# Moving the layer-1 key and value projections of the context from the late setup pieces into the first score phase, with PSUM banks, ScalarE evacuation and schedule tables adjusted

A Trainium2 kernel in raw Bass, reviewed for correctness before it was run.

## The reference

~~~python
import numpy as np
import jax
import jax.numpy as jnp
def _softmax(x, axis=-1):
    return jax.nn.softmax(x, axis=axis)
def _gelu(x):
    return jax.nn.gelu(x, approximate=True)
def _silu(x):
    return jax.nn.silu(x)
def _sigmoid(x):
    return jax.nn.sigmoid(x)
def _layernorm(x, axis=-1, eps=1e-05):
    m = jnp.mean(x, axis=axis, keepdims=True)
    v = jnp.var(x, axis=axis, keepdims=True)
    return (x - m) / jnp.sqrt(v + eps)
def _scatter_add(tgt, idx, src, axis=0):
    return tgt.at[idx].add(src)
def _segment_sum(src, seg, n):
    return jax.ops.segment_sum(src, seg, n)
kernel_name = 'mk_xattn_seq_d2_seqx_r4_09ae41'
def setup_inputs(seed: int=0):
    np.random.seed(seed)
    _w = jnp.asarray
    def _rec_inputs():
        import jax
        import jax.numpy as jnp
        _rk = jax.random.key(seed)
        x = 7.22e-05 + 1 * jax.random.normal(jax.random.fold_in(_rk, 1), (2, 1024, 256), jnp.float32)
        _lenS = 1024 - jax.random.randint(jax.random.fold_in(_rk, 7), (2,), 0, max(1, 1024 // 4) + 1, jnp.int32)
        _lenS2 = 77 - jax.random.randint(jax.random.fold_in(_rk, 8), (2,), 0, max(1, 77 // 4) + 1, jnp.int32)
        _ctx_1024P = jax.random.normal(jax.random.fold_in(_rk, 11), (2, 16, 256), jnp.float32)
        _ctx_1024c = jax.random.dirichlet(jax.random.fold_in(_rk, 511), 0.3 * jnp.ones((16,), jnp.float32), (2, 77))
        _ctx_1024t = jnp.einsum('bsk,bkd->bsd', _ctx_1024c, _ctx_1024P)
        _ctx_1024t = _ctx_1024t * jax.lax.rsqrt(jnp.mean(jnp.square(_ctx_1024t)) + 1e-12) * 0.953939
        ctx_1024 = 0.00208318 + 0.999174 * (_ctx_1024t + 0.3 * jax.random.normal(jax.random.fold_in(_rk, 611), (2, 77, 256), jnp.float32))
        return (x, ctx_1024)
    x, ctx_1024 = _rec_inputs()
    def _L0_xattn_setup():
        import jax, jax.numpy as jnp
        import numpy as np
        from functools import partial
        HEADS = 16
        DIM_HEAD = 64
        SCALE = DIM_HEAD ** (-0.5)
        MAX_ALLOWABLE = 256 * 256 * 8
        EPS = 1e-05
        def ln32(x, scale, bias):
            x32 = x.astype(jnp.float32)
            mean = jnp.mean(x32, axis=-1, keepdims=True)
            var = jnp.mean(jnp.square(x32 - mean), axis=-1, keepdims=True)
            y = (x32 - mean) * jax.lax.rsqrt(var + EPS) * scale.astype(jnp.float32) + bias.astype(jnp.float32)
            return y.astype(x.dtype)
        def heads_to_batch(t):
            b, s, d = t.shape
            return t.reshape(b, s, HEADS, d // HEADS).transpose(0, 2, 1, 3).reshape(b * HEADS, s, d // HEADS)
        def batch_to_heads(t):
            bh, s, dh = t.shape
            return t.reshape(bh // HEADS, HEADS, s, dh).transpose(0, 2, 1, 3).reshape(bh // HEADS, s, dh * HEADS)
        def _max_pow2(n):
            i = 1
            while n % 2 == 0:
                i *= 2
                n //= 2
            return i
        def sdpa(q, k, v):
            scores = jnp.einsum('bid,bjd->bij', q, k) * SCALE
            probs = jax.nn.softmax(scores, axis=2)
            return jnp.einsum('bij,bjd->bid', probs, v)
        def lowmem_attention(q, k, v):
            dimprod = q.shape[0] * q.shape[1] * k.shape[1]
            true_divisor = dimprod / MAX_ALLOWABLE
            if true_divisor < 1:
                n_splits = 1
            elif true_divisor >= q.shape[0]:
                n_splits = q.shape[0]
            else:
                nearest_pow2 = 2 ** np.round(np.log2(true_divisor))
                n_splits = int(min(_max_pow2(q.shape[0]), nearest_pow2))
            nq, nk, nv = [h.reshape(n_splits, h.shape[0] // n_splits, h.shape[-2], h.shape[-1]) for h in (q, k, v)]
            outs = jax.lax.scan(lambda c, a: (None, sdpa(*a)), None, (nq, nk, nv))[1]
            return outs.reshape(-1, outs.shape[-2], outs.shape[-1])
        def attention(x, ctx, Wq, Wkv, Wo, bo):
            q = x @ Wq
            k, v = jnp.split(ctx @ Wkv, 2, axis=-1)
            out = lowmem_attention(heads_to_batch(q), heads_to_batch(k), heads_to_batch(v))
            return batch_to_heads(out) @ Wo + bo
        def geglu_ff(x, Wff1, bff1, Wff2, bff2):
            h = x @ Wff1 + bff1
            lin, gelu = jnp.split(h, 2, axis=-1)
            h = lin * (gelu * jax.nn.sigmoid(1.702 * gelu))
            return h @ Wff2 + bff2
        key = jax.random.key(seed)
        ks = jax.random.split(key, 12)
        B, S, D, CTX = (4, 512, 256, 77)
        s = 0.02
        return {'hidden_states': jax.random.normal(ks[0], (B, S, D), jnp.float32), 'context': jax.random.normal(ks[1], (B, CTX, D), jnp.float32), 'Wq1': jax.random.normal(ks[2], (D, D), jnp.float32) * s, 'Wkv1': jax.random.normal(ks[3], (D, 2 * D), jnp.float32) * s, 'Wo1': jax.random.normal(ks[4], (D, D), jnp.float32) * s, 'bo1': jnp.zeros((D,), jnp.float32), 'Wq2': jax.random.normal(ks[5], (D, D), jnp.float32) * s, 'Wkv2': jax.random.normal(ks[6], (D, 2 * D), jnp.float32) * s, 'Wo2': jax.random.normal(ks[7], (D, D), jnp.float32) * s, 'bo2': jnp.zeros((D,), jnp.float32), 'Wff1': jax.random.normal(ks[8], (D, 8 * D), jnp.float32) * s, 'bff1': jnp.zeros((8 * D,), jnp.float32), 'Wff2': jax.random.normal(ks[9], (4 * D, D), jnp.float32) * s, 'bff2': jnp.zeros((D,), jnp.float32), 'ln1_s': jnp.ones((D,), jnp.float32), 'ln1_b': jnp.zeros((D,), jnp.float32), 'ln2_s': jnp.ones((D,), jnp.float32), 'ln2_b': jnp.zeros((D,), jnp.float32), 'ln3_s': jnp.ones((D,), jnp.float32), 'ln3_b': jnp.zeros((D,), jnp.float32)}
    _L0_xattn_all = _L0_xattn_setup()
    _L0_xattn_in = {k: v for k, v in _L0_xattn_all.items() if k in ('Wq1', 'Wkv1', 'Wo1', 'bo1', 'Wq2', 'Wkv2', 'Wo2', 'bo2', 'Wff1', 'bff1', 'Wff2', 'bff2', 'ln1_s', 'ln1_b', 'ln2_s', 'ln2_b', 'ln3_s', 'ln3_b')}
    del _L0_xattn_all
    def _L1_xattn_setup():
        import jax, jax.numpy as jnp
        import numpy as np
        H = 256
        EPS = 1e-08
        def rms_norm(x, w):
            rms = jax.lax.rsqrt(jnp.mean(x * x, axis=-1, keepdims=True) + EPS)
            return w * (x * rms)
        key = jax.random.key(seed)
        ks = jax.random.split(key, 12)
        B, S = (8, 512)
        scale = 1.0 / np.sqrt(H)
        return {'q': jax.random.normal(ks[0], (B, S, H), jnp.float32), 'k': jax.random.normal(ks[1], (B, S, H), jnp.float32), 'v': jax.random.normal(ks[2], (B, S, H), jnp.float32), 'Wq': jax.random.normal(ks[3], (H, H), jnp.float32) * scale, 'bq': jnp.zeros((H,), jnp.float32), 'Wk': jax.random.normal(ks[4], (H, H), jnp.float32) * scale, 'bk': jnp.zeros((H,), jnp.float32), 'Wv': jax.random.normal(ks[5], (H, H), jnp.float32) * scale, 'bv': jnp.zeros((H,), jnp.float32), 'Wfc': jax.random.normal(ks[6], (H, H), jnp.float32) * scale, 'bfc': jnp.zeros((H,), jnp.float32), 'norm_w': jnp.ones((H,), jnp.float32)}
    _L1_xattn_all = _L1_xattn_setup()
    _L1_xattn_in = {k: v for k, v in _L1_xattn_all.items() if k in ('Wq', 'bq', 'Wk', 'bk', 'Wv', 'bv', 'Wfc', 'bfc', 'norm_w')}
    del _L1_xattn_all
    return {'x': x, 'ctx_1024': ctx_1024, 'L0_xattn_Wq1': _L0_xattn_in['Wq1'], 'L0_xattn_Wkv1': _L0_xattn_in['Wkv1'], 'L0_xattn_Wo1': _L0_xattn_in['Wo1'], 'L0_xattn_bo1': _L0_xattn_in['bo1'], 'L0_xattn_Wq2': _L0_xattn_in['Wq2'], 'L0_xattn_Wkv2': _L0_xattn_in['Wkv2'], 'L0_xattn_Wo2': _L0_xattn_in['Wo2'], 'L0_xattn_bo2': _L0_xattn_in['bo2'], 'L0_xattn_Wff1': _L0_xattn_in['Wff1'], 'L0_xattn_bff1': _L0_xattn_in['bff1'], 'L0_xattn_Wff2': _L0_xattn_in['Wff2'], 'L0_xattn_bff2': _L0_xattn_in['bff2'], 'L0_xattn_ln1_s': _L0_xattn_in['ln1_s'], 'L0_xattn_ln1_b': _L0_xattn_in['ln1_b'], 'L0_xattn_ln2_s': _L0_xattn_in['ln2_s'], 'L0_xattn_ln2_b': _L0_xattn_in['ln2_b'], 'L0_xattn_ln3_s': _L0_xattn_in['ln3_s'], 'L0_xattn_ln3_b': _L0_xattn_in['ln3_b'], 'L1_xattn_Wq': _L1_xattn_in['Wq'], 'L1_xattn_bq': _L1_xattn_in['bq'], 'L1_xattn_Wk': _L1_xattn_in['Wk'], 'L1_xattn_bk': _L1_xattn_in['bk'], 'L1_xattn_Wv': _L1_xattn_in['Wv'], 'L1_xattn_bv': _L1_xattn_in['bv'], 'L1_xattn_Wfc': _L1_xattn_in['Wfc'], 'L1_xattn_bfc': _L1_xattn_in['bfc'], 'L1_xattn_norm_w': _L1_xattn_in['norm_w']}
def reference(x, ctx_1024, L0_xattn_Wq1, L0_xattn_Wkv1, L0_xattn_Wo1, L0_xattn_bo1, L0_xattn_Wq2, L0_xattn_Wkv2, L0_xattn_Wo2, L0_xattn_bo2, L0_xattn_Wff1, L0_xattn_bff1, L0_xattn_Wff2, L0_xattn_bff2, L0_xattn_ln1_s, L0_xattn_ln1_b, L0_xattn_ln2_s, L0_xattn_ln2_b, L0_xattn_ln3_s, L0_xattn_ln3_b, L1_xattn_Wq, L1_xattn_bq, L1_xattn_Wk, L1_xattn_bk, L1_xattn_Wv, L1_xattn_bv, L1_xattn_Wfc, L1_xattn_bfc, L1_xattn_norm_w):
    import jax
    import jax.numpy as jnp
    def _L0_xattn_ref(hidden_states, context, Wq1, Wkv1, Wo1, bo1, Wq2, Wkv2, Wo2, bo2, Wff1, bff1, Wff2, bff2, ln1_s, ln1_b, ln2_s, ln2_b, ln3_s, ln3_b):
        import jax, jax.numpy as jnp
        import numpy as np
        from functools import partial
        HEADS = 16
        DIM_HEAD = 64
        SCALE = DIM_HEAD ** (-0.5)
        MAX_ALLOWABLE = 256 * 256 * 8
        EPS = 1e-05
        def ln32(x, scale, bias):
            x32 = x.astype(jnp.float32)
            mean = jnp.mean(x32, axis=-1, keepdims=True)
            var = jnp.mean(jnp.square(x32 - mean), axis=-1, keepdims=True)
            y = (x32 - mean) * jax.lax.rsqrt(var + EPS) * scale.astype(jnp.float32) + bias.astype(jnp.float32)
            return y.astype(x.dtype)
        def heads_to_batch(t):
            b, s, d = t.shape
            return t.reshape(b, s, HEADS, d // HEADS).transpose(0, 2, 1, 3).reshape(b * HEADS, s, d // HEADS)
        def batch_to_heads(t):
            bh, s, dh = t.shape
            return t.reshape(bh // HEADS, HEADS, s, dh).transpose(0, 2, 1, 3).reshape(bh // HEADS, s, dh * HEADS)
        def _max_pow2(n):
            i = 1
            while n % 2 == 0:
                i *= 2
                n //= 2
            return i
        def sdpa(q, k, v):
            scores = jnp.einsum('bid,bjd->bij', q, k) * SCALE
            probs = jax.nn.softmax(scores, axis=2)
            return jnp.einsum('bij,bjd->bid', probs, v)
        def lowmem_attention(q, k, v):
            dimprod = q.shape[0] * q.shape[1] * k.shape[1]
            true_divisor = dimprod / MAX_ALLOWABLE
            if true_divisor < 1:
                n_splits = 1
            elif true_divisor >= q.shape[0]:
                n_splits = q.shape[0]
            else:
                nearest_pow2 = 2 ** np.round(np.log2(true_divisor))
                n_splits = int(min(_max_pow2(q.shape[0]), nearest_pow2))
            nq, nk, nv = [h.reshape(n_splits, h.shape[0] // n_splits, h.shape[-2], h.shape[-1]) for h in (q, k, v)]
            outs = jax.lax.scan(lambda c, a: (None, sdpa(*a)), None, (nq, nk, nv))[1]
            return outs.reshape(-1, outs.shape[-2], outs.shape[-1])
        def attention(x, ctx, Wq, Wkv, Wo, bo):
            q = x @ Wq
            k, v = jnp.split(ctx @ Wkv, 2, axis=-1)
            out = lowmem_attention(heads_to_batch(q), heads_to_batch(k), heads_to_batch(v))
            return batch_to_heads(out) @ Wo + bo
        def geglu_ff(x, Wff1, bff1, Wff2, bff2):
            h = x @ Wff1 + bff1
            lin, gelu = jnp.split(h, 2, axis=-1)
            h = lin * (gelu * jax.nn.sigmoid(1.702 * gelu))
            return h @ Wff2 + bff2
        x = hidden_states
        x = attention(ln32(x, ln1_s, ln1_b), ln32(x, ln1_s, ln1_b), Wq1, Wkv1, Wo1, bo1) + x
        x = attention(ln32(x, ln2_s, ln2_b), context, Wq2, Wkv2, Wo2, bo2) + x
        x = geglu_ff(ln32(x, ln3_s, ln3_b), Wff1, bff1, Wff2, bff2) + x
        return x
    def _L1_xattn_ref(q, k, v, Wq, bq, Wk, bk, Wv, bv, Wfc, bfc, norm_w):
        import jax, jax.numpy as jnp
        import numpy as np
        H = 256
        EPS = 1e-08
        def rms_norm(x, w):
            rms = jax.lax.rsqrt(jnp.mean(x * x, axis=-1, keepdims=True) + EPS)
            return w * (x * rms)
        Q = jnp.einsum('bsh,oh->bso', q, Wq) + bq
        K = jnp.einsum('bsh,oh->bso', k, Wk) + bk
        V = jnp.einsum('bsh,oh->bso', v, Wv) + bv
        scores = jnp.einsum('bqh,bkh->bqk', Q, K) / jnp.sqrt(jnp.float32(H))
        attn = jax.nn.softmax(scores, axis=-1)
        attn_out = jnp.einsum('bqk,bkh->bqh', attn, V)
        out = jnp.einsum('bsh,oh->bso', attn_out, Wfc) + bfc
        return rms_norm(out + q, norm_w)
    x = _L0_xattn_ref(x, ctx_1024, L0_xattn_Wq1, L0_xattn_Wkv1, L0_xattn_Wo1, L0_xattn_bo1, L0_xattn_Wq2, L0_xattn_Wkv2, L0_xattn_Wo2, L0_xattn_bo2, L0_xattn_Wff1, L0_xattn_bff1, L0_xattn_Wff2, L0_xattn_bff2, L0_xattn_ln1_s, L0_xattn_ln1_b, L0_xattn_ln2_s, L0_xattn_ln2_b, L0_xattn_ln3_s, L0_xattn_ln3_b)
    x = _L1_xattn_ref(x, ctx_1024, ctx_1024, L1_xattn_Wq, L1_xattn_bq, L1_xattn_Wk, L1_xattn_bk, L1_xattn_Wv, L1_xattn_bv, L1_xattn_Wfc, L1_xattn_bfc, L1_xattn_norm_w)
    return x
_drawn_inputs = setup_inputs
def setup_inputs(seed=0):
    import zlib
    import numpy as np
    out = dict(_drawn_inputs(seed))
    spreads = {'L0_xattn_bo1': (0.0, 0.425),
     'L0_xattn_bo2': (0.0, 0.398),
     'L0_xattn_bff1': (0.0, 0.525),
     'L0_xattn_bff2': (0.0, 0.334),
     'L0_xattn_ln1_s': (1.0, 0.6),
     'L0_xattn_ln1_b': (0.0, 0.8),
     'L0_xattn_ln2_s': (1.0, 0.6),
     'L0_xattn_ln2_b': (0.0, 2.0),
     'L0_xattn_ln3_s': (1.0, 0.6),
     'L0_xattn_ln3_b': (0.0, 2.0),
     'L1_xattn_bq': (0.0, 1.452),
     'L1_xattn_bk': (0.0, 2.0),
     'L1_xattn_bv': (0.0, 0.411),
     'L1_xattn_bfc': (0.0, 0.41),
     'L1_xattn_norm_w': (1.0, 0.2)}
    factors = {'L0_xattn_Wq1': 8.0,
     'L0_xattn_Wkv1': 5.247,
     'L0_xattn_Wo1': 5.506,
     'L0_xattn_Wq2': 64.0,
     'L0_xattn_Wkv2': 5.093,
     'L0_xattn_Wo2': 5.126}
    for name, (base, spread) in spreads.items():
        noise = np.random.default_rng([zlib.crc32(name.encode()), seed]).standard_normal(out[name].shape)
        drawn = base * np.exp(spread * noise) if base else spread * noise
        out[name] = jnp.asarray(drawn.astype(out[name].dtype))
    for name, factor in factors.items():
        out[name] = (out[name] * factor).astype(out[name].dtype)
    return out
~~~

## The kernel before

This version passed the check below.

Parts that the change does not touch are left out, as marked.

~~~python
from contextlib import ExitStack
import numpy as np
import concourse.bass as bass
from concourse import mybir
F32 = mybir.dt.float32
F32R = mybir.dt.float32r
F16 = mybir.dt.float16
BF16 = mybir.dt.bfloat16
I32 = mybir.dt.int32
ACT = mybir.ActivationFunctionType
ALU = mybir.AluOpType
AX = mybir.AxisListType
P = 128
B, S, D = 2, 1024, 256
T = B * S
NC = D // P
TILES = T // P
BLK = 512
BLOCKS = T // BLK
TPB = BLK // P
H, DH = 16, 16
HG = 4
GROUPS = B * H // HG
GPB = GROUPS // B
KC = S // P
CTX = 77
CTXP = 96
CTXE = CTX + 1
F = 4 * D
FC = F // P
TILE_ROWS, HT = 64, 2
HP = HG // HT
PARTS = 2
RING = 8
RING_2 = 6
HID_RING = 4
FF_LAG = 3
ROWS = 3 * DH
MROW = ROWS
KROWS = ROWS + PARTS
M_UNIT = 2.0 ** -15
BOUND_BITS = 202
SLOTS = 4
SCALE = 64 ** -0.5
L1_SCALE = 1.0 / 16.0
LN_EPS = 1e-5
RMS_EPS = 1e-8
Q_RUNS = ((0, 2), (2, 1))
K_RUNS = ((0, 1), (1, 2))
RUNS = HT * len(Q_RUNS)
HEADS = (0, 2, 1, 3)
COL_LN = 0
COL_FF = 12
COL_BQ, COL_BK, COL_BV = 28, 30, 32
N_COLS = 34
ROW_BO1, ROW_BO2, ROW_BFF2, ROW_W, ROW_BFC = range(5)
def build(nc, a):
    with ExitStack() as ctx:
        ends, sizes = {}, {}
        def sb(name, shape, dt=F32):
            t = ctx.enter_context(nc.sbuf_tensor(name, shape, dt))
# ... lines 62 to 66 left out
        def sem(name):
            return ctx.enter_context(nc.semaphore(name))
        def scratch(name, shape, dt):
            return nc.dram_tensor(name, shape, dt).ap()
# ... lines 71 to 130 left out
        unfit = sb("unfit", [P, 2])
        kT, vT, g1, cb = (sb(n, [P, NC, B * CTX]) for n in ("kT", "vT", "g1", "cb"))
        vw = sb("vw", [P, B, D])
        s1 = probs[:, :, :, :].rearrange("p a b c -> p (a b c)")[:, 0:BLOCKS * TPB * CTX].rearrange(
# ... lines 135 to 138 left out
        ps = ctx.enter_context(nc.psum_tensor("ps", [P, 8, BLK], F32))
        ST, PV, MISC = 4, 6, 7
        ST_RING = (4, 5, 7)
        CHAIN = 2
        x_in = [sem(f"x_in{i}") for i in range(BLOCKS)]
        w_in = {n: sem(f"{n}_in") for n in ("cols", "rows", "wqkv1", "wo1", "w2", "wo2", "wff", "wl1", "ctx", "k2")}
        k_in = [sem(f"k_in{i}") for i in range(SLOTS)]
        q_in = [[sem(f"q_in{h}{i}") for i in range(SLOTS)] for h in range(2)]
# ... lines 147 to 161 left out
        v_full, v_done = sem("v_full"), sem("v_done")
        su_full, su_done = sem("su_full"), sem("su_done")
        w1_hi, w1_lo, w2_split, x_hi_done, x_lo_done, hid_hi_done, hid_lo_done = (
            sem(n) for n in ("w1_hi", "w1_lo", "w2_split", "x_hi_done", "x_lo_done", "hid_hi_done", "hid_lo_done"))
# ... lines 166 to 176 left out
        IDENTS_SET, V_PADS_SET, MASK_SET, EARLY_SET, CONSTS = 5, 7, 8, 10, 17
        block = ctx.enter_context(nc.Block())
        LN1, ATT1, LN2, ATT2, LN3, X3 = range(6)
        LAST = GROUPS - 1
# ... lines 181 to 183 left out
        def rows_of(tile, n):
            return slice(TILE_ROWS * tile, TILE_ROWS * tile + n)
        def max_rows(tile):
            return slice(TILE_ROWS * tile + MROW, TILE_ROWS * tile + KROWS)
        TURNS = [(LN1, blk) for blk in range(BLOCKS)]
        TURNS += [(phase, 2 * b + i) for att, ln in ((ATT1, LN2), (ATT2, LN3)) for b in range(B)
                  for phase in (att, ln) for i in range(2)]
        TURNS += [(X3, blk) for blk in range(BLOCKS)]
        def turn_bank(phase, blk, c):
            if phase == LN1:
                return 2 * (blk % 2) + c
            return c if (phase, blk) == (ATT1, BLOCKS - 1) else CHAIN + c
        def out_bank(k):
            return CHAIN + k % 2 if k < 2 * TILES else WIDE[k % TPB]
        def proj_bank(u):
            return (4 if u < PROJ_2 else CHAIN) + u % 2
        def part(u):
            return part_1[:, u % RING, :, 0:width(u)] if u < PROJ_2 else part_2[:, (u - PROJ_2) % RING_2, :, :]
        def stored(u):
            return part_out[u % RING] if u < PROJ_2 else part2_out[(u - PROJ_2) % RING_2]
        CHAIN_1, CHAIN_2 = 17, 12
        TAIL = (1, 1, 1, 1, 1, 2, 1, 2, 1, 2, 2, 2)
        AHEAD, FIRST_S2 = 6, (0, 1, 0, 1, 0, 1, 0, 1) + (0,) * 8
        UNITS = 8
        def pieces(G, n):
            if G < len(PIECES_1):
                return PIECES_1[G][n]
            return PIECES_2[G - GROUPS // 2][n] if G >= GROUPS // 2 else 0
        PIECES_1 = ((1, 0, 1, 0, 1, 0, 1, 0), (1, 0, 1, 0, 1, 0, 0, 0))
        PIECES_2 = ((0, 0, 0, 0, 0, 0, 0, 1), (1, 0, 1, 0, 1, 0, 1, 0), (1, 0, 1, 0, 1, 0, 1, 0), (1, 0, 1, 0, 1, 0, 0, 0))
        SETUP_UNITS = ((2, 1), (2, 3), (2, 5), (3, 0), (3, 2), (3, 4), (3, 6), (4, 1), (4, 3))
        FF_PIECES = (1, 2, 2, 2, 2, 1, 1, 1)
        assert sum(TAIL) == CHAIN_1 == AHEAD + sum(FIRST_S2) + sum(pieces(G, n) for G in range(4) for n in range(UNITS))
        assert sum(FF_PIECES) == CHAIN_2 == sum(pieces(G, n) for G in range(4, GROUPS) for n in range(UNITS))
        LINEAR, GATE, WIDE = 4, 5, (0, 1, 6, 7)
        def x3_step(n):
            blk, i = divmod(n - FF_LAG - FC, FC)
            return (blk, i) if 0 <= blk < BLOCKS - 1 and n < FC * BLOCKS + FF_LAG else (0, None)
        def chunk_used(eng, n):
            blk, f = divmod(n, FC)
            if f == FC - 1:
                eng.wait_ge(y_full, 2 * TILES + TPB * (blk + 1))
            else:
                eng.wait_ge(narrowed, (FC - 1) * blk + f + 1)
        LEAD = 4
        ON_DVE = 3
        def maxima_split(eng, e):
            eng.wait_ge(m_step, 3 * min(e + 1, ON_DVE))
            if e >= ON_DVE:
                eng.wait_ge(m_parts, 3 * (e + 1 - ON_DVE))
        def st_tile(G, k, h):
            return 64 * G + 4 * k + h
        def st_bank(n):
            return ST_RING[n % len(ST_RING)]
        TURN_1, TURN_0 = 5, 13
        def s_tile(G, j, i):
            return 32 * G + 2 * j + i
        def s_slot(G, j, i):
            shifted = G > 0 and TURN_1 - LEAD <= j < TURN_0 - LEAD
            return (i + shifted) % 2
        def turn_slot(G, k):
            return 1 if k == TURN_0 and G < LAST else 0
        EARLY = 2
        PROJ = [(k, o, blk) for blk in range(2) for k in "qk" for o in range(NC)]
# ... lines 248 to 253 left out
        FIRST_PAIR = 2
        SETUP_1, SETUP_2 = B, 9
        FIRST_TILES = 11
        def first_of(blk):
# ... lines 258 to 274 left out
        def _(eng):
# ... lines 276 to 280 left out
            load_x(0)
            eng.dma_start(cols[:, :], a["cols"]).then_inc(w_in["cols"], 16)
            eng.dma_start(wq1[:, :, :], chunks(a["Wq1"])).then_inc(w_in["wqkv1"], 16)
            eng.dma_start(wkv1[:, :, :], chunks(a["Wkv1"])).then_inc(w_in["wqkv1"], 16)
            for blk in range(1, BLOCKS):
                load_x(blk)
            eng.dma_start(ctxT[:, :, :], chunks(a["ctxT"])).then_inc(w_in["ctx"], 16)
            eng.dma_start(wq2[:, :, :], chunks(a["Wq2"])).then_inc(w_in["w2"], 16)
            eng.dma_start(wkv2[:, :, :], chunks(a["Wkv2"])).then_inc(w_in["w2"], 16)
            for t, n in ((wql, "Wq"), (wkT, "WkT"), (wvT, "WvT"), (wfcT, "WfcT")):
                eng.dma_start(t[:, :, :], chunks(a[n])).then_inc(w_in["wl1"], 16)
            eng.dma_start(rows[:, :, :], a["rows"].partition_broadcast(P)).then_inc(w_in["rows"], 16)
            eng.dma_start(wo1[:, :, :], chunks(a["Wo1"])).then_inc(w_in["wo1"], 16)
            def store_parts(u):
                kind, o, blk = PROJ[u]
                eng.wait_ge(rest_done, u + 1)
                if kind == "k2":
                    dst = k2_d[o]
                elif kind == "k":
                    dst = k_d[NC * (blk // 2) + o, :, :, BLK * (blk % 2):BLK * (blk % 2) + BLK]
                else:
                    dst = {"q": q_d, "q2": q2_d}[kind][blk % 2, NC * (blk // 2) + o]
                eng.dma_start(dst.rearrange("i r n -> r i n"), part(u)).then_inc(stored(u), 16)
            def store_v(t):
                eng.wait_ge(v_done, t + 2)
                b, kc, pair = t // KC, t % KC, t // 2 % 2
                eng.dma_start(v_d[:, kc:kc + 2, GPB * P * b:GPB * P * b + GPB * P],
                              vstage[:, 2 * pair:2 * pair + 2, :, :].rearrange("p t h d -> p t (h d)")).then_inc(v_out[pair], 16)
            def load_stack(dst, src, gg, runs, done):
                for tile in range(HT):
                    at = HG * gg + HP * tile
# ... lines 312 to 352 left out
            load_group(3)
            eng.dma_start(wo2[:, :, :], chunks(a["Wo2"])).then_inc(w_in["wo2"], 16)
            eng.dma_start(wff1[:, :, :], chunks(a["Wff1"])).then_inc(w_in["wff"], 16)
            eng.dma_start(wff2[:, :, :], chunks(a["Wff2"])).then_inc(w_in["wff"], 16)
            for G in range(GROUPS):
                load_max(G, 1)
# ... lines 359 to 410 left out
        def _(eng):
# ... lines 412 to 435 left out
            assert done[0] == CONSTS
            eng.wait_ge(w_in["rows"], 16)
            for n, row in enumerate((ROW_BO1, ROW_BO2, ROW_BFF2)):
                for blk in range(BLOCKS):
                    eng.wait_ge(tok_ready, TPB * (BLOCKS * n + blk + 1))
                    xb = x[:, TPB * blk:TPB * blk + TPB, :]
                    eng.tensor_tensor(xb, xb, rows[:, row:row + 1, :].to_broadcast([P, TPB, D]), ALU.add).then_inc(bias_added, 1)
                if n == 1:
                    eng.wait_ge(w_in["wff"], 32)
                    eng.wait_ge(pv_done, 16 * GROUPS)
                    for f in range(0, FC, 2):
# ... lines 447 to 451 left out
                if n == 0:
                    parts_stored(eng, PROJ_2)
                    for b in range(B):
                        for o in range(NC):
                            for gg in range(2):
                                for tile in range(HT):
                                    for i, m in K_RUNS:
                                        row, at = TILE_ROWS * tile + DH * i, HG * gg + HP * tile
                                        eng.dma_start(k2[row:row + DH * m, b, 2 * o + gg, :, 0:CTX],
                                                      k2_d[o, 0:m, :, CTX * b:CTX * b + CTX].rearrange(
                                                          "i (r h) n -> (i r) h n", r=DH)[:, at:at + HP, :]
                                                      ).then_inc(w_in["k2"], 16)
                    n_m = HG * TPB
                    for at in range(ON_DVE, 2 * GROUPS):
# ... lines 466 to 470 left out
                        hi, lo = (mpart[:, half, 0:PARTS * n_m].rearrange("p (t i n) -> p t i n", t=HT, i=PARTS)[:, :, i, :]
                                  for i in range(PARTS))
                        eng.tensor_scalar(m, mm[:, half, 0:n_m], -M_UNIT, None, ALU.mult).then_inc(m_parts, 1)
                        eng.wait_ge(m_parts, done + 1)
                        eng.tensor_copy(hi, m.rearrange("p (t n) -> p t n", t=HT)).then_inc(m_parts, 1)
# ... lines 476 to 482 left out
        def _(eng):
# ... lines 484 to 589 left out
            turn(LN1, 0)
            eng.wait_ge(w_in["wqkv1"], 32)
            for blk in range(2):
                turned(LN1, blk)
                for i in range(TPB):
                    project(first_of(blk) + i)
                    if blk == 0 and i == 0:
                        eng.wait_ge(tops_read, 1)
                    values(TPB * blk + i)
                    if i == 1:
                        turn(LN1, blk + 1)
            turn(LN1, BLOCKS - 1)
            turned(LN1, BLOCKS - 2)
            eng.wait_ge(pool_step, EARLY_SET)
            tops(1)
            turned(LN1, BLOCKS - 1)
            first_scores = [(j, i) for j in range(FIRST_TILES) for i in range(2)]
            def tile_of_scores():
                if first_scores:
                    scores(0, *first_scores.pop(0))
            for blk in range(2, BLOCKS):
                for i in range(TPB):
                    project(first_of(blk) + i)
                    if TPB * (blk - 2) + i >= FIRST_PAIR:
                        tile_of_scores()
                    values(TPB * blk + i)
                    if TPB * (blk - 2) + i >= FIRST_PAIR:
                        tile_of_scores()
            eng.wait_ge(w_in["ctx"], 16)
            eng.wait_ge(w_in["w2"], 32)
            for u in range(PROJ_K2, PROJ_2):
                project(u)
                tile_of_scores()
            def setup(k, m, n, terms):
                if k < SETUP_1:
                    bank = 6 + k
                    eng.wait_ge(v_done, TILES - 1 + k)
                else:
                    bank = CHAIN + k % 2
                    if k >= SETUP_1 + 2:
                        eng.wait_ge(su_done, k - 1)
                for i, (lhs, rhs) in enumerate(terms):
                    mm_ = eng.matmul(ps[0:m, bank, 0:n], lhs, rhs, start=(i == 0), stop=(i == len(terms) - 1))
                mm_.then_inc(su_full, 1)
            cut = [slice(CTX * b, CTX * b + CTX) for b in range(B)]
            for b in range(B):
                setup(b, CTX, D, [(ctxT[:, c, cut[b]], wkv2[:, c, D:2 * D]) for c in range(NC)])
                tile_of_scores()
            while first_scores:
                tile_of_scores()
                if len(first_scores) == 2 * FIRST_TILES - 18:
                    eng.wait_ge(su_done, SETUP_1)
                    eng.wait_ge(m_step, 3)
                    eng.matmul(ps[0:96, MISC, 0:P], mpart[:, 0, :], identh[:, :], start=True, stop=True).then_inc(m_turned, 1)
            eng.wait_ge(rest_done, PROJ_2)
            def final_setup():
                eng.wait_ge(w_in["wl1"], 64)
                eng.wait_ge(w_in["rows"], 16)
                eng.wait_ge(c_bq, NC)
                eng.wait_ge(rest_done, len(PROJ))
                k = SETUP_1
                for w in (wkT, wvT):
                    for o in range(NC):
                        setup(k, P, B * CTX, [(w[:, c, P * o:P * o + P], ctxT[:, c, :]) for c in range(NC)])
                        k += 1
                        yield
                eng.wait_ge(su_done, SETUP_1 + 2 * NC)
                for o in range(NC):
                    setup(k, P, B * CTX, [(wql[:, c, P * o:P * o + P], kT[:, c, :]) for c in range(NC)])
                    k += 1
                    yield
                setup(k, P, B * CTX, [(bq_wide[:, c, :], kT[:, c, :]) for c in range(NC)])
                k += 1
                yield
                for b in range(B):
                    setup(k, CTX, D, [(vT[:, c, cut[b]], wfcT[:, c, :]) for c in range(NC)]
                          + [(ones[0:1, 0:CTX], rows[0:1, ROW_BFC, :])])
                    k += 1
                    yield
            def chain(n, b):
                att, ln, w = ((ATT1, LN2, wo1), (ATT2, LN3, wo2))[n]
                eng.wait_ge(w_in[("wo1", "wo2")[n]], 16)
                if (n, b) == (0, 0):
                    eng.wait_ge(s_red, 32 * GROUPS)
                if (n, b) == (1, 0):
                    eng.wait_ge(su_done, SETUP_1 + SETUP_2)
                for blk in (2 * b, 2 * b + 1):
                    turn(att, blk)
                    yield
                turned(att, 2 * b + 1)
                for i in range(KC):
                    k = TILES * n + KC * b + i
                    if i >= 2:
                        eng.wait_ge(y_added, k - 1)
                    t = i % TPB
                    for c in range(NC):
                        mm_ = eng.matmul(ps[:, out_bank(k), 0:D], attT[i // TPB][:, c, P * t:P * t + P], w[:, c, :],
                                         start=(c == 0), stop=(c == NC - 1))
                    mm_.then_inc(y_full, 1)
                    yield
                for blk in (2 * b, 2 * b + 1):
                    turn(ln, blk)
                    yield
                    if n == 0:
                        turned(ln, blk)
                        for o in range(NC):
                            project(PROJ_2 + NC * blk + o)
                            yield
                if n == 0:
                    yield
            def scores_t(G, k, h):
                slot = G % SLOTS
# ... lines 702 to 710 left out
            def weigh(G, k):
# ... lines 712 to 720 left out
                mm_.then_inc(pv_done, 1)
            def turn_out(e, bank):
                eng.wait_ge(out_copied, e + 1)
                for t in range(TPB):
                    mm_ = eng.transpose(ps[:, bank, P * t:P * t + P], outT[:, e % 2, P * t:P * t + P], ident[:, :])
                mm_.then_inc(out_turned, 1)
            def turn_max(G, half, bank):
                maxima_split(eng, 2 * G + half)
                eng.matmul(ps[0:96, bank, 0:P], mpart[:, half, :], identh[:, :], start=True, stop=True).then_inc(m_turned, 1)
            def turns(G, k):
                bank = 2 * turn_slot(G, k)
                if G < LAST:
                    eng.wait_ge(s_red, s_tile(G + 1, k - LEAD, 0) - 1)
# ... lines 734 to 737 left out
                if k == TURN_1:
                    if G > 0:
                        turn_out(2 * G - 1, bank)
                    turn_max(G, 1, bank + 1)
                else:
                    turn_out(2 * G, bank)
                    if G < LAST:
                        turn_max(G + 1, 0, bank + 1)
            def step(G, k):
                lead, j = (G, k + 16 - LEAD) if k < LEAD else (G + 1, k - LEAD)
# ... lines 748 to 849 left out
            advance(after_self, AHEAD)
            eng.wait_ge(w_in["k2"], 16 * RUNS * B * GPB)
            for n, count in enumerate(FIRST_S2):
                G, t = divmod(n, KC)
# ... lines 854 to 868 left out
            def widen(n):
# ... lines 870 to 876 left out
                for i, bank, read, full in ((1, GATE, gate_done, ff_gate), (0, LINEAR, hid_done, ff_full)):
                    if n >= 1:
                        eng.wait_ge(read, n)
                    for c in range(NC):
                        wh, wl = (w[:, c, i, f, :] for w in (wff1_hi, wff1_lo))
# ... lines 882 to 958 left out
        def _(eng):
            def turn_copy(phase, blk):
                for c in range(NC):
# ... lines 962 to 967 left out
                    else:
                        i = COL_LN + 4 * (LN1, LN2, LN3).index(phase)
                        eng.activation(xT[:, c, BLK * blk:BLK * blk + BLK], src, ACT.Identity,
                                       scale=cols[:, i + c:i + c + 1], bias=cols[:, i + 2 + c:i + 3 + c]).then_inc(turn_done, 1)
            def high(u):
                n = width(u)
# ... lines 974 to 990 left out
            def widen_cols(n):
                for c in range(NC):
                    i = 2 * NC * n + c
                    eng.activation(wide[:, n, c, :], ones[:, :], ACT.Identity, scale=ln_sq[:, i:i + 1], bias=ln_sq[:, i + NC:i + NC + 1])
            eng.wait_ge(w_in["cols"], 16)
            eng.activation(ln_sq[:, :], cols[:, 0:8], ACT.Square).then_inc(wide_done, 1)
            eng.wait_ge(wide_done, 1)
            widen_cols(0)
            eng.wait_ge(w_in["wqkv1"], 32)
            eng.activation(w_sq[:, :, 0:D], wq1[:, :, :], ACT.Square)
            eng.activation(w_sq[:, :, D:2 * D], wkv1[:, :, 0:D], ACT.Square).then_inc(w_squared, 1)
            turn_copy(LN1, 0)
            eng.wait_ge(pool_step, V_PADS_SET)
            for blk in range(BLOCKS):
                if blk == 2:
                    eng.wait_ge(w_in["w2"], 32)
                    eng.wait_ge(w_in["ctx"], 16)
                    eng.wait_ge(tops_full, 1)
                    widen_cols(1)
                    eng.activation(w_sq[:, :, 0:D], wq2[:, :, :], ACT.Square)
                    eng.activation(w_sq[:, :, D:2 * D], wkv2[:, :, 0:D], ACT.Square)
                    eng.activation(ctx_sq, ctxT[:, :, :], ACT.Square).then_inc(w_squared, 1)
                    turn_copy(LN1, BLOCKS - 1)
                for i in range(TPB):
                    u = first_of(blk) + i
                    high(u)
                    values(TPB * blk + i)
                    if blk < 2 and i == 1:
                        turn_copy(LN1, blk + 1)
            for u in range(PROJ_K2, PROJ_2):
                high(u)
            def max_copy(e, half, bank):
                eng.wait_ge(m_turned, e + 1)
                eng.activation(mT[0:PARTS * HG * TPB, half, :], ps[0:PARTS * HG * TPB, bank, 0:P], ACT.Copy).then_inc(m_copied, 1)
            eng.wait_ge(pool_step, CONSTS)
            for b in range(B):
                eng.wait_ge(su_full, b + 1)
                eng.activation(v2[0:CTX, b, :, :].rearrange("p g (h d) -> p (g h) d", h=HG)[:, :, 0:DH],
                               ps[0:CTX, 6 + b, 0:D].rearrange("p (h d) -> p h d", h=H), ACT.Copy).then_inc(su_done, 1)
            max_copy(0, 0, MISC)
            def chain(n, b):
                att, ln = ((ATT1, LN2), (ATT2, LN3))[n]
                for blk in (2 * b, 2 * b + 1):
                    turn_copy(att, blk)
                    yield
                for _ in range(KC):
                    yield
                u = PROJ_2 + 2 * NC * b
                for blk in (2 * b, 2 * b + 1):
                    turn_copy(ln, blk)
                    yield
                    if n == 0:
                        for o in range(NC):
                            high(u)
                            u += 1
                            yield
                if n == 0:
                    yield
            def exps(G, k, h):
                n = st_tile(G, k, h)
                eng.wait_ge(st_full, n + 1)
                if h == 0 and 16 * G + k >= 2:
                    eng.wait_ge(pv_done, 16 * G + k - 1)
                eng.activation(probs[:, k % 2, HEADS[h], :], ps[:, st_bank(n), :], ACT.Exp, scale=unfit[:, 0:1]).then_inc(exp_done, 1)
            def out_copy(e):
                eng.wait_ge(pv_done, 8 * e + 8)
                eng.wait_ge(out_turned, EARLY + e - 1)
                eng.activation(outT[:, e % 2, :], ps[:, PV, :], ACT.Copy).then_inc(out_copied, 1)
            def step(G, k):
                if k == 1 and G > 0:
# ... lines 1061 to 1117 left out
            advance(after_self, AHEAD)
            for n, count in enumerate(FIRST_S2):
                if divmod(n, KC) == (1, 3):
                    max_copy_2(0)
# ... lines 1122 to 1127 left out
            for n in range(6):
                cross_unit(GROUPS, n)
                if n == 0:
                    parts_stored(eng, len(PROJ))
                    eng.wait_ge(w_in["wff"], 32)
                    eng.wait_ge(st_full, 64 * GROUPS + UNITS * GROUPS)
                    w1_high(0)
# ... lines 1135 to 1144 left out
            for n in range(FC * BLOCKS):
# ... lines 1146 to 1150 left out
                eng.activation(gate[:, n % 2, :], ps[:, GATE, :], ACT.Gelu_apprx_sigmoid,
                               bias=cols[:, i:i + 1]).then_inc(gate_done, 1)
                if n >= 1:
                    hid_high(n - 1)
# ... lines 1155 to 1201 left out
        def _(eng):
# ... lines 1203 to 1212 left out
            def finish_norm():
                for _ in under_way[0]:
                    pass
            def root_steps(v, y, w, h, scale, e, ready=None):
                for out, ops in ((w, (v, scale, e, ALU.mult, ALU.add)), (h, (w, -0.5, None, ALU.mult)),
                                 (y.bitcast(I32), (w.bitcast(I32), -0.5, float(0x5F3759DF), ALU.mult, ALU.add))):
# ... lines 1219 to 1258 left out
            def reduce_tile(G, j, i):
# ... lines 1260 to 1265 left out
                dst = mm[:, half, :].rearrange("p (i a x) -> p i a x", i=2, a=HT)[:, i, :, jj]
                eng.tensor_reduce(dst, ps[:, 2 * slot:2 * slot + 2, :], AX.X, ALU.max).then_inc(s_red, 1)
            def split_max(done, s, n):
                hi, lo = (mpart[:, s, 0:PARTS * n].rearrange("p (t i n) -> p t i n", t=HT, i=PARTS)[:, :, i, :] for i in range(PARTS))
                m = mm[:, s, 0:n].rearrange("p (t n) -> p t n", t=HT)
                eng.tensor_scalar(hi, m, -M_UNIT, None, ALU.mult).then_inc(m_step, 1)
                eng.wait_ge(m_step, done + 1)
                eng.scalar_tensor_tensor(out=lo, in0=m, scalar=-M_UNIT, in1=hi,
# ... lines 1274 to 1329 left out
            def first_reduces():
                for j in range(FIRST_TILES):
                    for i in range(2):
                        reduce_tile(0, j, i)
                        if (j, i) == (7, 1):
                            maxima(0, 0)
                        yield
            first_tiles = first_reduces()
            for blk in range(2, BLOCKS):
# ... lines 1339 to 1345 left out
            for u in range(PROJ_K2, PROJ_2):
                remainder(u)
                next(first_tiles)
            def add(n, i):
                k = TILES * n + i
                eng.wait_ge(y_full, k + 1)
                eng.wait_ge(bias_added, BLOCKS * n + i // TPB + 1)
                eng.tensor_tensor(x[:, i, :], ps[:, out_bank(k), 0:D], x[:, i, :], ALU.add).then_inc(y_added, 1)
            def chain(n, b):
                for _ in range(2):
                    yield
                for i in range(KC):
                    blk, t = divmod(KC * b + i, TPB)
                    add(n, KC * b + i)
                    tick()
                    if t > 0:
# ... lines 1362 to 1371 left out
                    tick()
                    yield
                    tick()
                u = PROJ_2 + 2 * NC * b
                for i in range(2):
                    if i > 0:
                        finish_norm()
                    yield
                    if n == 0:
                        for o in range(NC):
                            remainder(u)
                            u += 1
                            yield
                if n == 0:
                    yield
            def step(G, k):
                lead, j = (G, k + 16 - LEAD) if k < LEAD else (G + 1, k - LEAD)
# ... lines 1389 to 1396 left out
                    for i in range(2):
                        reduce_tile(lead, j, i)
                if k == LEAD - 1:
                    maxima(G, 1)
                if k == LEAD + 7 and G < LAST:
                    maxima(G + 1, 0)
            def attended(e, bank):
                G, half = divmod(e, 2)
                eng.wait_ge(out_turned, EARLY + e + 1)
                v = ps[:, bank, :].rearrange("p (t h d) -> p t h d", t=TPB, h=HG)
                r = rec[:, half, :].rearrange("p (t h) -> p t h", t=TPB)
                eng.reciprocal(r, v[:, :, :, DH]).then_inc(rec_done, 1)
                eng.wait_ge(rec_done, e + 1)
                pair, gg = divmod(G % GROUPS, 2)
                n = TPB * P
                start = 2 * n * pair + n * half
                dst = by_group[:, start:start + n].rearrange("p (t x) -> p t x", t=TPB)[:, :, 64 * gg:64 * gg + 64]
                eng.tensor_tensor(dst.rearrange("p t (h d) -> p t h d", h=HG), v[:, :, :, 0:DH],
                                  r.unsqueeze(3).to_broadcast([P, TPB, HG, DH]), ALU.mult).then_inc(att_done, 1)
            by_group = tok[:, :, :].rearrange("p t d -> p (t d)")
            for _ in first_tiles:
                pass
            tail = chain(0, 0)
            for G in range(GROUPS):
                for k in range(16):
                    step(G, k)
                    if G == LAST and k >= LEAD:
                        advance(tail, TAIL[k - LEAD])
            attended(2 * GROUPS - 1, 0)
            def final_setup():
                k = [SETUP_1]
                def read(m, n):
                    k[0] += 1
                    eng.wait_ge(su_full, k[0])
                    return ps[0:m, CHAIN + (k[0] - 1) % 2, 0:n]
                for dst, c0 in ((kT, COL_BK), (vT, COL_BV)):
                    for o in range(NC):
                        eng.tensor_scalar(dst[:, o, :], read(P, B * CTX), cols[:, c0 + o:c0 + o + 1], None, ALU.add).then_inc(su_done, 1)
                        yield
                for o in range(NC):
                    eng.tensor_copy(g1[:, o, :], read(P, B * CTX)).then_inc(su_done, 1)
                    yield
                eng.tensor_copy(cb[:, 0, :], read(P, B * CTX)).then_inc(su_done, 1)
                yield
                eng.wait_ge(pool_step, CONSTS)
                for b in range(B):
                    eng.tensor_copy(vw[0:CTX, b, :], read(CTX, D)).then_inc(su_done, 1)
                    yield
            def w1_low(f):
                lo, w, hi = (v[:, :, :, f, :] for v in (wff1_lo, wff1_v, wff1_hi))
                eng.wait_ge(w1_hi, f + 1)
                eng.tensor_tensor(lo, w, hi.bitcast(F32), ALU.subtract).then_inc(w1_lo, 1)
            def x_low(blk):
                cut = slice(BLK * blk, BLK * blk + BLK)
                eng.wait_ge(x_hi_done, blk + 1)
                eng.tensor_tensor(x_lo[:, :, cut], xT[:, :, cut], x_hi[blk % 2][:, :, :].bitcast(F32), ALU.subtract).then_inc(x_lo_done, 1)
            def reduce_2(G, m):
                n = KC // 2 * G + m
                eng.wait_ge(s2_full, n + 1)
                half, t0 = divmod(2 * m, TPB)
                dst = mm[:, G % 2, :].rearrange("p (a f q t) -> p a f q t", a=HT, f=2, q=HP)[:, :, half, :, t0:t0 + 2]
                eng.tensor_reduce(dst, ps[:, 0:HT, 0:HG * CTXE].rearrange("p a (q t n) -> p a q t n", q=HP, t=2)[:, :, :, :, 0:CTX],
                                  AX.X, ALU.max).then_inc(s2_red, 1)
                tick()
                if m == KC // 2 - 1:
                    eng.wait_ge(s2_red, KC // 2 * (G + 1))
                    split_max(3 * ON_DVE + 2 * G, G % 2, 32)
            def attended_2(G, half):
                attended(2 * GROUPS + 2 * G + half, MISC)
# ... lines 1466 to 1474 left out
            advance(after_self, AHEAD)
            for n, count in enumerate(FIRST_S2):
                if n % 2 == 0:
                    reduce_2(*divmod(n // 2, KC // 2))
# ... lines 1479 to 1481 left out
            for G in range(GROUPS):
                for n in range(UNITS):
                    cross_unit(G, n)
                    if (G, n) in SETUP_UNITS:
                        next(fillers)
                    advance(after_self if G < GPB else after_cross, pieces(G, n))
# ... lines 1488 to 1495 left out
            def hidden(n):
# ... lines 1497 to 1502 left out
                eng.scalar_tensor_tensor(out=hid[:, n % 2, :], in0=ps[:, LINEAR, :],
                                         scalar=cols[:, COL_FF + f:COL_FF + f + 1], in1=gate[:, n % 2, :],
                                         op0=ALU.add, op1=ALU.mult).then_inc(hid_done, 1)
            def hid_low(n):
                eng.wait_ge(hid_hi_done, n + 1)
                eng.tensor_tensor(hid_lo[:, n % HID_RING, :], hid[:, n % 2, :], hid_hi[:, n % HID_RING, :].bitcast(F32),
                                  ALU.subtract).then_inc(hid_lo_done, 1)
            def l1_max(blk):
                b = blk // 2
                eng.wait_ge(l_full, blk + 1)
                eng.tensor_tensor(s1[:, blk, :, :], ps[:, CHAIN, 0:TPB * CTX].rearrange("p (t n) -> p t n", t=TPB),
                                  cb[:, 0:1, CTX * b:CTX * b + CTX].to_broadcast([P, TPB, CTX]), ALU.add).then_inc(l_added, 1)
                eng.wait_ge(l_added, blk + 1)
                eng.tensor_reduce(m1[:, blk, :], s1[:, blk, :, :], AX.X, ALU.max).then_inc(l_max, 1)
                eng.wait_ge(l_max, 2 * blk + 1)
                eng.tensor_scalar(nm1[:, blk, :], m1[:, blk, :], -L1_SCALE, None, ALU.mult).then_inc(l_max, 1)
            def l1_residual(blk):
                eng.wait_ge(l_exp, TPB * (blk + 1))
                link(eng.reciprocal(r1[:, blk, :], sum1[:, blk, :]))
                for t in range(TPB):
                    n = TPB * blk + t
                    eng.wait_ge(l_pv, n + 1)
                    eng.scalar_tensor_tensor(out=x[:, n, :], in0=ps[:, WIDE[t], 0:D], scalar=r1[:, blk, t:t + 1],
                                             in1=x[:, n, :], op0=ALU.mult, op1=ALU.add).then_inc(l_y, 1)
            def l1_root(blk):
                eng.wait_ge(l_sq, TPB * (blk + 1))
# ... lines 1529 to 1565 left out
def kernel(**inputs):
# ... lines 1567 to 1592 left out
    aps = {n[3:]: nc.dram_tensor(n, t.shape, mybir.dt.from_np(t.dtype), kind="ExternalInput").ap()
           for n, t in arrays.items()}
    aps["out"] = nc.dram_tensor("out", (B, S, D), F32, kind="ExternalOutput").ap()
# ... lines 1596 to 1599 left out
~~~

## The change

The four setup products that form `kT` and `vT` depend only on the context and the layer-1 weights, so they need not wait for the cross-attention phase. The change issues them on TensorE right after the two `v2` setups, through banks 6 and 7, with one first-phase score tile after each. ScalarE evacuates them with `ACT.Identity` and a bias column instead of VectorE. The late `final_setup` shrinks from nine pieces to five, and `SETUP_UNITS` is thinned to match.

~~~diff
--- before.py
+++ after.py
@@ -210,9 +210,10 @@
                 return PIECES_1[G][n]
             return PIECES_2[G - GROUPS // 2][n] if G >= GROUPS // 2 else 0
         PIECES_1 = ((1, 0, 1, 0, 1, 0, 1, 0), (1, 0, 1, 0, 1, 0, 0, 0))
         PIECES_2 = ((0, 0, 0, 0, 0, 0, 0, 1), (1, 0, 1, 0, 1, 0, 1, 0), (1, 0, 1, 0, 1, 0, 1, 0), (1, 0, 1, 0, 1, 0, 0, 0))
-        SETUP_UNITS = ((2, 1), (2, 3), (2, 5), (3, 0), (3, 2), (3, 4), (3, 6), (4, 1), (4, 3))
+        SETUP_UNITS = ((2, 1), (2, 4), (3, 0), (3, 4), (4, 1))
+        SETUP_EARLY = 4
         FF_PIECES = (1, 2, 2, 2, 2, 1, 1, 1)
         assert sum(TAIL) == CHAIN_1 == AHEAD + sum(FIRST_S2) + sum(pieces(G, n) for G in range(4) for n in range(UNITS))
         assert sum(FF_PIECES) == CHAIN_2 == sum(pieces(G, n) for G in range(4, GROUPS) for n in range(UNITS))
         LINEAR, GATE, WIDE = 4, 5, (0, 1, 6, 7)
@@ -621,40 +622,36 @@
                 project(u)
                 tile_of_scores()
             def setup(k, m, n, terms):
                 if k < SETUP_1:
-                    bank = 6 + k
                     eng.wait_ge(v_done, TILES - 1 + k)
                 else:
-                    bank = CHAIN + k % 2
-                    if k >= SETUP_1 + 2:
-                        eng.wait_ge(su_done, k - 1)
+                    eng.wait_ge(su_done, k - 1)
+                bank = (6 if k < SETUP_1 + SETUP_EARLY else CHAIN) + k % 2
                 for i, (lhs, rhs) in enumerate(terms):
                     mm_ = eng.matmul(ps[0:m, bank, 0:n], lhs, rhs, start=(i == 0), stop=(i == len(terms) - 1))
                 mm_.then_inc(su_full, 1)
             cut = [slice(CTX * b, CTX * b + CTX) for b in range(B)]
             for b in range(B):
                 setup(b, CTX, D, [(ctxT[:, c, cut[b]], wkv2[:, c, D:2 * D]) for c in range(NC)])
                 tile_of_scores()
+            eng.wait_ge(w_in["wl1"], 64)
+            for i, w in enumerate((wkT, wvT)):
+                for o in range(NC):
+                    setup(SETUP_1 + NC * i + o, P, B * CTX, [(w[:, c, P * o:P * o + P], ctxT[:, c, :]) for c in range(NC)])
+                    tile_of_scores()
             while first_scores:
                 tile_of_scores()
                 if len(first_scores) == 2 * FIRST_TILES - 18:
-                    eng.wait_ge(su_done, SETUP_1)
+                    eng.wait_ge(su_done, SETUP_1 + SETUP_EARLY)
                     eng.wait_ge(m_step, 3)
                     eng.matmul(ps[0:96, MISC, 0:P], mpart[:, 0, :], identh[:, :], start=True, stop=True).then_inc(m_turned, 1)
             eng.wait_ge(rest_done, PROJ_2)
             def final_setup():
-                eng.wait_ge(w_in["wl1"], 64)
                 eng.wait_ge(w_in["rows"], 16)
                 eng.wait_ge(c_bq, NC)
                 eng.wait_ge(rest_done, len(PROJ))
-                k = SETUP_1
-                for w in (wkT, wvT):
-                    for o in range(NC):
-                        setup(k, P, B * CTX, [(w[:, c, P * o:P * o + P], ctxT[:, c, :]) for c in range(NC)])
-                        k += 1
-                        yield
-                eng.wait_ge(su_done, SETUP_1 + 2 * NC)
+                k = SETUP_1 + SETUP_EARLY
                 for o in range(NC):
                     setup(k, P, B * CTX, [(wql[:, c, P * o:P * o + P], kT[:, c, :]) for c in range(NC)])
                     k += 1
                     yield
@@ -1026,8 +1023,14 @@
             for b in range(B):
                 eng.wait_ge(su_full, b + 1)
                 eng.activation(v2[0:CTX, b, :, :].rearrange("p g (h d) -> p (g h) d", h=HG)[:, :, 0:DH],
                                ps[0:CTX, 6 + b, 0:D].rearrange("p (h d) -> p h d", h=H), ACT.Copy).then_inc(su_done, 1)
+            for i, (dst, c0) in enumerate(((kT, COL_BK), (vT, COL_BV))):
+                for o in range(NC):
+                    k = SETUP_1 + NC * i + o
+                    eng.wait_ge(su_full, k + 1)
+                    eng.activation(dst[:, o, :], ps[:, 6 + k % 2, 0:B * CTX], ACT.Identity,
+                                   bias=cols[:, c0 + o:c0 + o + 1]).then_inc(su_done, 1)
             max_copy(0, 0, MISC)
             def chain(n, b):
                 att, ln = ((ATT1, LN2), (ATT2, LN3))[n]
                 for blk in (2 * b, 2 * b + 1):
@@ -1423,17 +1426,13 @@
                     if G == LAST and k >= LEAD:
                         advance(tail, TAIL[k - LEAD])
             attended(2 * GROUPS - 1, 0)
             def final_setup():
-                k = [SETUP_1]
+                k = [SETUP_1 + SETUP_EARLY]
                 def read(m, n):
                     k[0] += 1
                     eng.wait_ge(su_full, k[0])
                     return ps[0:m, CHAIN + (k[0] - 1) % 2, 0:n]
-                for dst, c0 in ((kT, COL_BK), (vT, COL_BV)):
-                    for o in range(NC):
-                        eng.tensor_scalar(dst[:, o, :], read(P, B * CTX), cols[:, c0 + o:c0 + o + 1], None, ALU.add).then_inc(su_done, 1)
-                        yield
                 for o in range(NC):
                     eng.tensor_copy(g1[:, o, :], read(P, B * CTX)).then_inc(su_done, 1)
                     yield
                 eng.tensor_copy(cb[:, 0, :], read(P, B * CTX)).then_inc(su_done, 1)
~~~

## The check

The check is the build for the chip, then a run in the instruction-level simulator with its race detector on. The run must end, and the outputs must be finite and agree with the reference within bounds. The ways it can end:

A. it passes
B. a data race: two accesses to the same memory (SBUF, PSUM or DRAM) that nothing orders, a PSUM bank conflict among them
C. a semaphore race: a wait that different increments can meet, or an increment or clear that is not ordered with a wait and can change what the wait sees
D. deadlock or hang: instructions wait on each other for ever, whether the build finds the cycle, the simulator stops, or the run times out
E. NaN or inf turns up in an output or on the way
F. wrong values: finite, but they differ from the reference by more than the check allows
G. a read of memory that was never written or still holds another tile's data, or an access out of bounds
H. the build refuses the kernel: no space, an operand or instruction that the hardware rules do not allow, or a check of the builder such as low-precision accumulation
I. the chip stops the program with an error

## The review, before the run

**Score-tile countdown on TensorE (least trusted).** The first transpose of the maxima sits inside `while first_scores:`, behind the exact test `if len(first_scores) == 2 * FIRST_TILES - 18:`. With `FIRST_TILES = 11` the list starts at 22 and the test needs exactly 4 left, just after a pop inside this loop.

Pops before the loop:
- Blocks 2 and 3 give eight (blk, i) positions. Six pass `>= FIRST_PAIR`, with two pops each: 12.
- `range(PROJ_K2, PROJ_2)` holds the k2 units. The stores to `k2_d[o]` and the loads over `range(NC)` show two of them: 2 pops.
- The two `setup(b, ...)` calls: 2 pops.

Before the change that is 16 pops, leaving 6. The loop goes to 5, then 4, and the test fires.

The change adds four `tile_of_scores()` calls, so 20 pops leave 2 on entry. The loop sees lengths 1 and 0, never 4. The count of k2 units does not matter: with x of them the loop is entered with at most 4 - x left, so after its first pop at most 3 remain.

The guarded block is therefore never emitted. It holds `wait_ge(su_done, SETUP_1 + SETUP_EARLY)`, `wait_ge(m_step, 3)` and the `eng.matmul(ps[0:96, MISC, 0:P], ...)` that performs `.then_inc(m_turned, 1)`.

**Who waits for it.** ScalarE runs `max_copy(0, 0, MISC)` next, which begins `eng.wait_ge(m_turned, e + 1)`, that is `m_turned >= 1`. The next visible increment is `turn_max(G, 1, bank + 1)` at `k == TURN_1`, that is k = 5 of group 0 on TensorE.

TensorE cannot get there. Transposed score tiles have four per k and a ring of three banks, `ST_RING = (4, 5, 7)`, emptied only by ScalarE's `exps`. Those come after `max_copy` in ScalarE's stream. The max rows of group 0 also come from `mT`, which `max_copy` writes, so the load behind the first `scores_t` probably stalls even earlier. ScalarE waits for TensorE, TensorE waits for ScalarE, and VectorE and the queues starve behind them.

**Other places checked**
- Banks 6 and 7 for k = 2..5: `eng.wait_ge(su_done, k - 1)` makes setup k wait for the copy of k - 2, which used the same bank. Safe.
- The first two setups keep the `v_done` waits 15 and 16. Safe.
- Late setups k = 6..10 use banks 2 and 3. VectorE reads `CHAIN + (k[0] - 1) % 2` starting from `su_full >= 7`, so the parity matches.
- k = 6 reads `kT`. It waits for `su_done >= 5`, and `kT` is complete at 4. The `vT` readers, k = 9 and 10, wait for 8 and 9. Safe without the lost wait.
- Totals: 2 + 4 + 5 = 11 increments of `su_full` and `su_done`, equal to `SETUP_1 + SETUP_2`. Five yields match five `SETUP_UNITS` entries on both engines.
- `su_done` changes writer from ScalarE to VectorE at k = 6, where the first VectorE increment follows TensorE's `exp_done` waits on ScalarE's later `exps`. Ordered.
- ScalarE reads `cols` after its own `w_in["cols"]` wait. `wl1` is queued at the start and waited for at 64.
- Numerics: `ACT.Identity` with a per-partition bias equals the earlier `ALU.add`. Shapes are [128, 154] fp32, 616 bytes, inside one 2 KiB bank.
- Bank 7 would be reused by transposed score tile n = 2 without the old ordering through the maxima transpose. That is a possible race, but the stall should come first.

No visible assert counts the emitted transposes, so the build should go through and the simulator should stop with engines waiting.

Chances: A 2%, B 3%, C 1%, D 91%, E 0.5%, F 1%, G 0.5%, H 0.5%, I 0.5%.

Forecast: D

## The result

The version deadlocked.

~~~text
DeadlockException: Deadlock detected!
simulate(): machine quiescent with 53 timeline(s) still parked — deadlock:
  core 0 I-1001: parked on DeviceAcquire { device: Engine { engine: PE, component: WAIT_STAGE }, role: OTHER, parts: DeviceParts { mask: 65535, mode: 0 } }
  core 0 I-1002: parked on DeviceAcquire { device: Engine { engine: PE, component: ISSUE_QUEUE }, role: OTHER, parts: DeviceParts { mask: 65535, mode: 0 } }
  core 0 I-1002: parked on DeviceAcquire { device: Engine { engine: PE, component: WAIT_STAGE }, role: OTHER, parts: DeviceParts { mask: 65535, mode: 0 } }
  core 0 I-177: parked on SemWait { wait: SyncWait { sync_type: semaphore, id: 195, ant_name: Some("m_copied"), wait_mode: sem_ge_imm, wait_value: Some(1), wait_reg: None }, receive_overhead_ns: 0 }
  core 0 I-564: parked on SemWait { wait: SyncWait { sync_type: semaphore, id: 197, ant_name: Some("m_read"), wait_mode: sem_ge_imm, wait_value: Some(1), wait_reg: None }, receive_overhead_ns: 8 }
  core 0 I-5785: parked on SemWait { wait: SyncWait { sync_type: semaphore, id: 194, ant_name: Some("m_turned"), wait_mode: sem_ge_imm, wait_value: Some(1), wait_reg: None }, receive_overhead_ns: 8 }
  core 0 I-5792: parked on DeviceAcquire { device: Engine { engine: Activation, component: WAIT_STAGE }, role: OTHER, parts: DeviceParts { mask: 65535, mode: 0 } }
  core 0 I-7969: parked on SemWait { wait: SyncWait { sync_type: semaphore, id: 186, ant_name: Some("s_full"), wait_mode: sem_ge_imm, wait_value: Some(23), wait_reg: None }, receive_overhead_ns: 7 }
  core 0 I-7971: parked on DeviceAcquire { device: Engine { engine: DVE, component: WAIT_STAGE }, role: OTHER, parts: DeviceParts { mask: 65535, mode: 0 } }
  core 0 I-7973: parked on DeviceAcquire { device: Engine { engine: DVE, component: WAIT_STAGE }, role: OTHER, parts: DeviceParts { mask: 65535, mode: 0 } }
  core 0 I-7975: parked on DeviceAcquire { device: Engine { engine: DVE, component: WAIT_STAGE }, role: OTHER, parts: DeviceParts { mask: 65535, mode: 0 } }
  core 0 I-7977: parked on DeviceAcquire { device: Engine { engine: DVE, component: WAIT_STAGE }, role: OTHER, parts: DeviceParts { mask: 65535, mode: 0 } }
  core 0 I-7979: parked on DeviceAcquire { device: Engine { engine: DVE, component: WAIT_STAGE }, role: OTHER, parts: DeviceParts { mask: 65535, mode: 0 } }
  core 0 I-7981: parked on DeviceAcquire { device: Engine { engine: DVE, component: WAIT_STAGE }, role: OTHER, parts: DeviceParts { mask: 65535, mode: 0 } }
[cut]
~~~

## The repair

A later version passed the same check. Against the failing version:

~~~diff
--- before.py
+++ after.py
@@ -632,25 +632,26 @@
                 mm_.then_inc(su_full, 1)
             cut = [slice(CTX * b, CTX * b + CTX) for b in range(B)]
             for b in range(B):
                 setup(b, CTX, D, [(ctxT[:, c, cut[b]], wkv2[:, c, D:2 * D]) for c in range(NC)])
                 tile_of_scores()
             eng.wait_ge(w_in["wl1"], 64)
             for i, w in enumerate((wkT, wvT)):
                 for o in range(NC):
                     setup(SETUP_1 + NC * i + o, P, B * CTX, [(w[:, c, P * o:P * o + P], ctxT[:, c, :]) for c in range(NC)])
-                    tile_of_scores()
+                    if o == 0:
+                        tile_of_scores()
             while first_scores:
-                tile_of_scores()
                 if len(first_scores) == 2 * FIRST_TILES - 18:
                     eng.wait_ge(su_done, SETUP_1 + SETUP_EARLY)
                     eng.wait_ge(m_step, 3)
                     eng.matmul(ps[0:96, MISC, 0:P], mpart[:, 0, :], identh[:, :], start=True, stop=True).then_inc(m_turned, 1)
+                tile_of_scores()
             eng.wait_ge(rest_done, PROJ_2)
             def final_setup():
                 eng.wait_ge(w_in["rows"], 16)
                 eng.wait_ge(c_bq, NC)
                 eng.wait_ge(rest_done, len(PROJ))
                 k = SETUP_1 + SETUP_EARLY
                 for o in range(NC):
                     setup(k, P, B * CTX, [(wql[:, c, P * o:P * o + P], kT[:, c, :]) for c in range(NC)])
                     k += 1
~~~

## Which parts matter

Each of these was run through the same check:

- only the part of the repair at lines 648 to 648 (from `eng.wait_ge(rest_done, PROJ_2)`) of the failing version: deadlocked, as before

## Why

**The lines.** TensorE emits the first transpose of the maxima only inside `while first_scores:`, under the exact test `if len(first_scores) == 2 * FIRST_TILES - 18:`. With `FIRST_TILES = 11` the list starts with 22 entries and the test asks for 4. The loop runs while the program is being built, so a missed test leaves the instructions out of the program.

**The arithmetic.** `tile_of_scores()` pops one entry per call.

- Blocks 2 and 3 have six positions that pass `>= FIRST_PAIR`, with two pops each: 12.
- The k2 units pop once each. `PROJ` is partly left out, but `k2_d[o]` and `NC = 2` point to two units: 2.
- The two `setup(b, ...)` calls: 2.

Before the change this left 6 entries. The loop popped to 5, then to 4, and the transpose followed the 18th score tile. The change adds four pops, which leaves 2. The loop then tests at 1 and 0 only. The result does not hang on the k2 count: with x units at most 4 - x entries remain on entry, and the pop comes before the test.

What is lost is `wait_ge(su_done, SETUP_1 + SETUP_EARLY)`, `wait_ge(m_step, 3)` and the matmul into `MISC` with `.then_inc(m_turned, 1)`.

**The stall.** On ScalarE, `max_copy(0, 0, MISC)` stands after the `v2`, `kT` and `vT` copies and before the group work that holds `exps`. It waits for `m_turned` to reach 1.

On TensorE the increment should have stood before the group stream. The next one in the visible code is `turn_max(G, 1, bank + 1)` at `k == TURN_1`, k = 5 of group 0. By then TensorE needs transposed score banks back. There are four tiles per k on the three banks of `ST_RING`, and in the visible code only `exps` empties them. So ScalarE waits for a later TensorE instruction, which in turn needs ScalarE work placed behind that wait.

**The message.** I-5785 on `m_turned` with value 1 matches `max_copy` with e = 0. I-177 waits for `m_copied` 1, which `max_copy` raises. The Activation entry is queued behind. The DVE entries stand with I-7969 on `s_full` 23. The first tiles are numbered 0 to 21, so 23 fits the wait for tile 22, `s_tile(0, 11, 0)`, though the body of that wait is left out. It suggests that all 22 first score tiles were issued.

**The repair.** `if o == 0:` cuts the four new pops to two, so 18 are made and 4 entries remain. Moving `tile_of_scores()` below the test lets the loop test at 4 before popping. The transpose is emitted again after the 18th score tile, as in the passing version. That cures the cause.

One part was run alone: the added `tile_of_scores()` at the end of the loop body. It deadlocked, as the count predicts: entry with 2, test at 1, then empty.

The other parts were not run alone. By the same count:

- `if o == 0:` alone enters with 4 and tests at 3 and below.
- `if o == 0:` with the added last pop, the first pop kept, enters with 4 and tests at 3 and 1.
- The whole move of the pop without `if o == 0:` tests at 2 and 1.
- Removing the first pop without adding the last would leave the build looping.

So all of the repair is needed as long as the constant stays. Changing the constant to 21 in the failing version would make the test fire at length 1 (not run).

**Not settled.** The shown part of the list names no semaphore for PE, so the wait that holds TensorE is not known. The load behind `m_copied` may stop it before the bank ring does. Who raises `m_read`, the wait of I-564, is not shown either.

## On a chip

It would hang on a chip too: the instruction that raises `m_turned` in time is absent from the program, so ScalarE's wait cannot be met before work that lies behind it. This rests on the code and on the Trainium skill's "Debugging Trainium Hangs", which lists an unsatisfiable set of semaphore waits as a cause of kernel hangs; no run on a chip is shown.

## The review in hindsight

The review named the fault and the right letter. The step that decided it was the countdown: "The change adds four `tile_of_scores()` calls, so 20 pops leave 2 on entry. The loop sees lengths 1 and 0, never 4." It treated an exact equality in a build-time loop as an emission condition and counted every pop before it.

It also closed its one uncertain number: "with x of them the loop is entered with at most 4 - x left, so after its first pop at most 3 remain." The left-out part of `PROJ` therefore could not overturn the finding.

It then carried the missing increment to its waiter, `max_copy(0, 0, MISC)`, and to the next increment, `turn_max` at k = 5 of group 0. The tool's wait on `m_turned` for 1 is that place. Its remark that the load behind `mT` probably stalls earlier agrees with the wait on `m_copied`, although the wait that holds TensorE itself is not shown.

## What to carry to other kernels

When a change adds or moves calls that consume a build-time work list, recount the list at every test on its length. A test for an exact length inside a drain loop emits nothing if earlier calls have already passed that length, and here the build did not complain. For each semaphore whose increment stands under such a test, check that the increment is still emitted, and ahead of the first wait on it in the order the engines need. Check also whether the test comes before or after the pop, because that shifts the count by one.
